# A change to a kernel

A Trainium2 kernel in Tile for eight cores. Each change is traced through the code before it is run; then its result is given, and at the end why.

## The inputs

From the reference program:

~~~python
kernel_name = 'mk_xattn_seq_d1_seqx_r8_48d724'
~~~

The reference program's inputs, by name, type and shape, before any split over the cores:

~~~text
x: bfloat16 [8, 256, 128]
ctx_768: bfloat16 [8, 1601, 96]
L0_xattn_wq1: bfloat16 [128, 1024]
L0_xattn_wk1: bfloat16 [128, 1024]
L0_xattn_wv1: bfloat16 [128, 1024]
L0_xattn_wo1: bfloat16 [1024, 128]
L0_xattn_bo1: bfloat16 [128]
L0_xattn_g1: bfloat16 [128]
L0_xattn_b1: bfloat16 [128]
L0_xattn_wq2: bfloat16 [128, 1024]
L0_xattn_wk2: bfloat16 [96, 1024]
L0_xattn_wv2: bfloat16 [96, 1024]
L0_xattn_wo2: bfloat16 [1024, 128]
L0_xattn_bo2: bfloat16 [128]
L0_xattn_g2: bfloat16 [128]
L0_xattn_b2: bfloat16 [128]
L0_xattn_w_ff1: bfloat16 [128, 1024]
L0_xattn_b_ff1: bfloat16 [1024]
L0_xattn_w_ff2: bfloat16 [512, 128]
L0_xattn_b_ff2: bfloat16 [128]
L0_xattn_g3: bfloat16 [128]
L0_xattn_b3: bfloat16 [128]
~~~

## The kernel

This version passes the check below.

~~~python
from concourse import bass, mybir
BF = mybir.dt.bfloat16
F32 = mybir.dt.float32
I32 = mybir.dt.int32
ACTF = mybir.ActivationFunctionType
OP = mybir.AluOpType
AX = mybir.AxisListType
ET = mybir.EngineType
ALL = ("core_a", "core_b", "hbm")
def input_shard_spec():
    return {"x": (ALL, None, None), "ctx_768": (ALL, None, None)}
def kernel(tc, ins, outs):
    nc = tc.nc
    out = outs[0]
    W = {k[len("L0_xattn_"):]: v for k, v in ins.items() if k.startswith("L0_xattn_")}
    x_d = ins["x"][0, :, :]
    c_d = ins["ctx_768"][0, :, :]
    with (
        tc.sbuf_pool(name="const", bufs=1) as cp,
        tc.sbuf_pool(name="work", bufs=3) as wp,
    ):
        def ct(shape, dt, name):
            return cp.tile(shape, dt, name=name)
        x_sb = ct([128, 2, 128], BF, "x_sb")
        vt1 = ct([2, 128], BF, "vt1")
        vt = ct([128, 128], BF, "vt")
        ident = ct([128, 128], BF, "ident")
        zw = ct([128, 512], BF, "zw")
        wq1 = ct([128, 1024], BF, "wq1")
        wk1 = ct([128, 1024], BF, "wk1")
        wv1 = ct([128, 1024], BF, "wv1")
        wv2 = ct([96, 1024], BF, "wv2")
        wo1 = ct([128, 8, 128], BF, "wo1")
        wo2 = ct([128, 8, 128], BF, "wo2")
        wf1 = ct([128, 1024], BF, "wf1")
        wf2 = ct([128, 4, 128], BF, "wf2")
        cst = ct([128, 13, 96], BF, "cst")
        ones = ct([128, 1], F32, "ones")
        neg_half = ct([128, 2], F32, "neg_half")
        vcol1 = ct([128, 2], F32, "vcol1")
        vcol = ct([128, 15], F32, "vcol")
        rall = ct([128, 2, 2, 16], F32, "rall")
        hT = ct([128, 256], BF, "hT")
        qT1 = ct([128, 8, 256], BF, "qT1")
        kT1 = ct([128, 8, 256], BF, "kT1")
        v1 = ct([128, 2, 16, 65], BF, "v1")
        condT = ct([96, 13, 124], BF, "condT")
        wqT = ct([128, 8, 128], BF, "wqT")
        wkT = ct([128, 8, 96], BF, "wkT")
        A = ct([128, 16, 96], BF, "A")
        V2 = ct([128, 13, 16, 65], BF, "V2")
        x1 = ct([128, 2, 128], F32, "x1")
        x2 = ct([128, 2, 128], F32, "x2")
        h2T = ct([128, 2, 128], BF, "h2T")
        h3T = ct([128, 2, 128], BF, "h3T")
        QT = ct([96, 2, 16, 128], BF, "QT")
        oT = ct([128, 2, 8, 128], BF, "oT")
        y = ct([128, 2, 128], BF, "y")
        every = ct([128, 8, 256], BF, "every")
        on_s = [ct([128, 1024], BF, f"on_s{t}") for t in range(2)]
        on_x = [ct([128, 1024], BF, f"on_x{t}") for t in range(2)]
        gg0 = ct([128, 512], F32, "gg0")
        as0 = ct([128, 512], F32, "as0")
        ge0 = ct([128, 512], F32, "ge0")
        ge1 = ct([128, 512], F32, "ge1")
        Av = A[:].rearrange("p (a b) c -> p a b c", b=2)
        nc.sync.dma_start(out=x_sb[:], in_=x_d.rearrange("(p t) d -> p t d", t=2))
        h0, h1 = slice(0, 512), slice(512, 1024)
        nc.sync.dma_start(out=wq1[:, h0], in_=W["wq1"][:, h0])
        nc.sync.dma_start(out=wk1[:, h0], in_=W["wk1"][:, h0])
        nc.sync.dma_start(out=vt1[0:1, :], in_=W["g1"][:].unsqueeze(0))
        nc.sync.dma_start(out=vt1[1:2, :], in_=W["b1"][:].unsqueeze(0))
        nc.sync.dma_start(out=cst[0:123, :, :], in_=c_d[0:1599, :].rearrange("(p c) d -> p c d", c=13))
        nc.sync.dma_start(out=cst[123:124, 0:2, :], in_=c_d[1599:1601, :].unsqueeze(0))
        nc.sync.dma_start(out=wq1[:, h1], in_=W["wq1"][:, h1])
        nc.sync.dma_start(out=wk1[:, h1], in_=W["wk1"][:, h1])
        nc.sync.dma_start(out=wv1[:], in_=W["wv1"][:, :])
        nc.sync.dma_start_transpose(out=wkT[:], in_=W["wk2"][:, :])
        nc.sync.dma_start_transpose(out=wqT[:], in_=W["wq2"][:, :])
        nc.sync.dma_start(out=wo1[:], in_=W["wo1"][:, :].rearrange("(c p) d -> p c d", p=128))
        nc.sync.dma_start(out=wv2[:], in_=W["wv2"][:, :])
        nc.sync.dma_start(out=wo2[:], in_=W["wo2"][:, :].rearrange("(c p) d -> p c d", p=128))
        nc.sync.dma_start(out=wf1[:], in_=W["w_ff1"][:, :])
        nc.sync.dma_start(out=wf2[:], in_=W["w_ff2"][:, :].rearrange("(c p) d -> p c d", p=128))
        nc.vector.memset(zw[:], 0.0)
        nc.gpsimd.memset(neg_half[:], -0.5)
        nc.gpsimd.memset(ident[:], 0.0)
        nc.gpsimd.affine_select(out=ident[:], in_=ident[:], compare_op=OP.not_equal, fill=1.0,
                                base=0, pattern=[[-1, 128]], channel_multiplier=1)
        nc.vector.memset(vt[:], 0.0)
        nc.gpsimd.memset(condT[:, 2:13, 123:124], 0.0)
        nc.gpsimd.memset(v1[:, :, :, 64:65], 1.0)
        nc.gpsimd.memset(ones[:], 1.0)
        def sel(r):
            return ident[:, r:r + 1].to_broadcast([128, 128])
        P = {}
        def tile_of(tag, shape, dt, name):
            return P[tag].tile(list(shape), dt, name=name, tag=tag)
        def acc(name, shape=(128, 512), dt=F32):
            return tile_of("acc", shape, dt, name)
        def misc(name, shape=(128, 512), dt=F32):
            return tile_of("misc", shape, dt, name)
        def sct(name, shape=(128, 2, 512), dt=F32):
            return tile_of("sc", shape, dt, name)
        def ccopy(eng, o, i):
            if eng == "a":
                nc.scalar.copy(o, i)
            else:
                nc.vector.tensor_copy(o, i)
        def ln_stats(src, mv):
            st = wp.tile([128, 6], F32, name="bnst")
            nc.vector.bn_stats(out=st[:], in_=src)
            nc.vector.bn_aggr(out=mv, in_=st[:])
        def ln_rstd(var, rs, n):
            ve = wp.tile([128, 2], F32, name="ve")
            nc.vector.tensor_scalar(out=ve[:, 0:n], in0=var, scalar1=1e-5, scalar2=None, op0=OP.add)
            nc.gpsimd.tensor_tensor(out=rs, in0=ve[:, 0:n], in1=neg_half[:, 0:n], op=OP.pow)
        def ln_norm(src, mean, rs):
            nrm = wp.tile([128, 128], BF, name="nrm")
            nc.vector.tensor_scalar(out=nrm[:], in0=src, scalar1=mean, scalar2=rs, op0=OP.subtract, op1=OP.mult)
            return nrm
        def ln_T(nrm, vc, hT_out, ptile):
            pt = ptile("pt", (128, 128), BF)
            nc.tensor.transpose(pt[:], nrm[:], ident[:])
            nc.vector.tensor_scalar(out=hT_out, in0=pt[:], scalar1=vc[:, 0:1], scalar2=vc[:, 1:2],
                                    op0=OP.mult, op1=OP.add)
        def ln_a(src):
            mv = wp.tile([128, 2], F32, name="mv")
            rs = wp.tile([128, 1], F32, name="rs")
            ln_stats(src, mv[:])
            ln_rstd(mv[:, 1:2], rs[:], 1)
            return src, mv, rs
        def ln_b(st, vc, hT_out, ptile):
            src, mv, rs = st
            nrm = ln_norm(src, mv[:, 0:1], rs[:])
            ln_T(nrm, vc, hT_out, ptile)
        def cond_T(c0, n, rows, eng, ptile):
            pc = ptile("pc", (96, 1024), BF)
            for i in range(n):
                nc.tensor.transpose(pc[:, i * 124:i * 124 + rows], cst[0:rows, c0 + i, :], ident[0:rows, 0:rows])
            ccopy(eng, condT[:, c0:c0 + n, 0:rows], pc[:, 0:n * 124].rearrange("p (a b) -> p a b", b=124)[:, :, 0:rows])
        v2_done = set()
        def v2_chunk(j, c, eng, ptile):
            pb = ptile("pv2")
            nc.tensor.matmul(pb[0:124, :], lhsT=condT[:, c, :], rhs=wv2[:, j * 512:(j + 1) * 512], start=True, stop=True)
            ccopy(eng, V2[0:124, c, 8 * j:8 * j + 8, 0:64], pb[0:124, :].rearrange("p (h d) -> p h d", d=64))
            v2_done.add((j, c))
        def a_build(p0, par, eng, ptile):
            pa = ptile("pa")
            for i in range(4):
                nc.tensor.matmul(pa[:, i * 96:(i + 1) * 96], lhsT=wqT[par * 64:(par + 1) * 64, p0 + i, :],
                                 rhs=wkT[par * 64:(par + 1) * 64, p0 + i, :], start=True, stop=True)
            ccopy(eng, Av[:, p0:p0 + 4, par, :], pa[:, 0:384].rearrange("p (a c) -> p a c", c=96))
        def qk_proj(g, which, eng, ptile):
            w, dst = (wq1, qT1) if which == "q" else (wk1, kT1)
            pq = ptile("pqk")
            for i in range(2):
                nc.tensor.matmul(pq[:, i * 256:(i + 1) * 256], lhsT=w[:, (2 * g + i) * 128:(2 * g + i + 1) * 128], rhs=hT[:], start=True, stop=True)
            ccopy(eng, dst[:, 2 * g:2 * g + 2, :].rearrange("p a b -> p (a b)"), pq[:])
        def v1_proj(c, j, eng, ptile):
            pb = ptile("pv1")
            nc.tensor.matmul(pb[:], lhsT=hT[:, c * 128:(c + 1) * 128], rhs=wv1[:, j * 512:(j + 1) * 512], start=True, stop=True)
            ccopy(eng, v1[:, c, 8 * j:8 * j + 8, 0:64], pb[:].rearrange("p (h d) -> p h d", d=64))
        def self_scores(t, g, neg=None, warm=0):
            sc = sct("sc1")
            for _ in range(warm):
                nc.tensor.matmul(sc[:, 0, :], lhsT=zw[:, 0:128], rhs=zw[:], start=True, stop=True)
            scv = sc[:].rearrange("p b (c a q) -> p b c a q", c=2, a=2)
            for c in range(2):
                for i in range(2):
                    p = 2 * g + i
                    for par in range(2):
                        sl = slice(par * 64, par * 64 + 64)
                        nc.tensor.matmul(scv[:, par, c, i, :], lhsT=kT1[sl, p, c * 128:(c + 1) * 128],
                                         rhs=qT1[sl, p, t * 128:(t + 1) * 128], start=True, stop=neg is None)
                        if neg is not None:
                            h = 2 * p + par
                            nc.tensor.matmul(scv[:, par, c, i, :], lhsT=neg["sel"][:, h:h + 1].to_broadcast([128, 128]),
                                             rhs=neg["mT"][:], start=False, stop=True)
            e1 = wp.tile([128, 2, 2, 2, 128], BF, name="e1", bufs=8)
            nc.scalar.activation(e1[:].rearrange("p a b c d -> p (a b c d)"), sc[:].rearrange("p a b -> p (a b)"), ACTF.Exp, scale=0.125)
            return e1
        def norm_out(ac, rr, on, g):
            acv = ac[:, 0:260].rearrange("p (h d) -> p h d", d=65)
            nc.vector.reciprocal(rr, acv[:, :, 64])
            nc.vector.tensor_tensor(out=on[:, g * 256:(g + 1) * 256].rearrange("p (h d) -> p h d", d=64), in0=acv[:, :, 0:64],
                                    in1=rr.unsqueeze(2).to_broadcast([128, 4, 64]), op=OP.mult)
        def self_pv(t, g, e1, on, ptile):
            ac = ptile("ac1")
            first = True
            for c in range(2):
                for i in range(2):
                    for par in range(2):
                        hh = 2 * i + par
                        nc.tensor.matmul(ac[:, hh * 65:(hh + 1) * 65], lhsT=e1[:, par, c, i, :], rhs=v1[:, c, 4 * g + hh, :],
                                         start=first, stop=(c == 1), skip_group_check=True)
                        first = False
            norm_out(ac, rall[:, 0, t, 4 * g:4 * g + 4], on, g)
        def o_T(on, t, i0, n, eng, ptile):
            po = ptile("po", (128, 1024), BF)
            for i in range(n):
                nc.tensor.transpose(po[:, i * 128:(i + 1) * 128], on[:, (i0 + i) * 128:(i0 + i + 1) * 128], ident[:])
            ccopy(eng, oT[:, t, i0:i0 + n, :].rearrange("p a b -> p (a b)"), po[:, 0:n * 128])
        def o_proj(ps, wo, t, i0, n, brow=None, xres=None):
            if brow is not None:
                nc.tensor.matmul(ps, lhsT=sel(brow), rhs=vt[:], start=True, stop=False)
            if xres is not None:
                nc.tensor.matmul(ps, lhsT=ident[:], rhs=xres, start=False, stop=False)
            for i in range(i0, i0 + n):
                nc.tensor.matmul(ps, lhsT=oT[:, t, i, :], rhs=wo[:, i, :], start=False, stop=(i == 7))
        def q2_proj(t, g, eng, ptile):
            pq = ptile("pq2")
            for i in range(4):
                nc.tensor.matmul(pq[0:96, i * 128:(i + 1) * 128], lhsT=A[:, 4 * g + i, :], rhs=h2T[:, t, :], start=True, stop=True)
            ccopy(eng, QT[:, t, 4 * g:4 * g + 4, :].rearrange("p a b -> p (a b)"), pq[0:96, :])
        def x_scores(items, neg=None):
            sc = sct("sc2")
            for i, (t, g, c) in enumerate(items):
                nc.tensor.matmul(sc[0:124, i, :], lhsT=condT[:, c, :], rhs=QT[:, t, 4 * g:4 * g + 4, :],
                                 start=True, stop=neg is None, skip_group_check=neg is not None)
                if neg is not None:
                    for hh in range(4):
                        h = 4 * g + hh
                        nc.tensor.matmul(sc[0:124, i, hh * 128:(hh + 1) * 128], lhsT=neg["sel"][:, h:h + 1].to_broadcast([128, 124]),
                                         rhs=neg["mT"][:], start=False, stop=True, skip_group_check=True)
            return sc
        def x_exp(sc, items):
            n = len(items)
            e2 = wp.tile([128, 2, 4, 128], BF, name="e2", bufs=16)
            nc.scalar.activation(e2[0:124, 0:n].rearrange("p a b c -> p (a b c)"), sc[0:124, 0:n, :].rearrange("p a b -> p (a b)"), ACTF.Exp, scale=0.125)
            return e2
        acs = {}
        def x_pv(e2, i, item, on):
            t, g, c = item
            if c == 0:
                acs[t, g] = acc("ac2")
            ac = acs[t, g]
            kk = 124 if c < 2 else 123
            for hh in range(4):
                nc.tensor.matmul(ac[:, hh * 65:(hh + 1) * 65], lhsT=e2[0:kk, i, hh, :], rhs=V2[0:kk, c, 4 * g + hh, :],
                                 start=(c == 0 and hh == 0), stop=(c == 12), skip_group_check=True)
            if c == 12:
                norm_out(ac, rall[:, 1, t, 4 * g:4 * g + 4], on, g)
        def ff1_bias(k, ps):
            for i in range(4):
                nc.tensor.matmul(ps[:, i * 128:(i + 1) * 128], lhsT=vt[:], rhs=sel(4 + 4 * k + i),
                                 start=(i == 0), stop=False, skip_group_check=True)
        def ff1_main(t, k, ps):
            for i in range(4):
                f = 4 * k + i
                nc.tensor.matmul(ps[:, i * 128:(i + 1) * 128], lhsT=wf1[:, f * 128:(f + 1) * 128], rhs=h3T[:, t, :],
                                 start=False, stop=True, skip_group_check=True)
        def ff2(t, a_src, ge, po):
            u = wp.tile([128, 4, 128], BF, name="u")
            nc.tensor.matmul(po, lhsT=sel(14), rhs=vt[:], start=True, stop=False)
            for hf in range(2):
                fs = slice(256 * hf, 256 * hf + 256)
                nc.vector.tensor_tensor(out=u[:, 2 * hf:2 * hf + 2, :].rearrange("p a b -> p (a b)"), in0=a_src[:, fs], in1=ge[:, fs], op=OP.mult)
                for i in range(2 * hf, 2 * hf + 2):
                    nc.tensor.matmul(po, lhsT=u[:, i, :], rhs=wf2[:, i, :], start=False, stop=(i == 3))
            nc.vector.tensor_tensor(out=y[:, t, :], in0=po, in1=x2[:, t, :], op=OP.add)
        with (
            tc.manual_schedule(engines={ET.PE, ET.Activation, ET.DVE, ET.Pool}),
            tc.psum_pool(name="sc", bufs=2) as P["sc"],
            tc.psum_pool(name="acc", bufs=2) as P["acc"],
            tc.psum_pool(name="misc", bufs=2) as P["misc"],
        ):
            wt = sct("warm")
            for i in range(8):
                nc.tensor.matmul(wt[:, 0, :], lhsT=zw[:, 0:128], rhs=zw[:], start=True, stop=True)
            mv1 = ct([128, 2, 2], F32, "mv1")
            rs1 = ct([128, 2], F32, "rs1")
            for t in range(2):
                ln_stats(x_sb[:, t, :], mv1[:, t, :])
            ln_rstd(mv1[:, :, 1], rs1[:], 2)
            nrm1 = [ln_norm(x_sb[:, t, :], mv1[:, t, 0:1], rs1[:, t:t + 1]) for t in range(2)]
            nc.gpsimd.memset(V2[:, :, :, 64:65], 1.0)
            for i, n in enumerate(["g2", "b2", "bo1"]):
                r = {"g2": 0, "b2": 1, "bo1": 12}[n]
                nc.gpsimd.dma_start(out=vt[r:r + 1, :], in_=W[n][:].unsqueeze(0))
            nc.gpsimd.dma_start(out=vt[4:12, :], in_=W["b_ff1"][:].rearrange("(a b) -> a b", b=128))
            for r, n in ((2, "g3"), (3, "b3"), (13, "bo2"), (14, "b_ff2")):
                nc.gpsimd.dma_start(out=vt[r:r + 1, :], in_=W[n][:].unsqueeze(0))
            pv = misc("pv", (128, 128), BF)
            nc.tensor.transpose(pv[:, 0:2], vt1[:], ident[0:2, 0:2])
            nc.vector.tensor_copy(vcol1[:], pv[:, 0:2])
            ln_T(nrm1[0], vcol1, hT[:, 0:128], misc)
            ln_T(nrm1[1], vcol1, hT[:, 128:256], misc)
            v2q = [(j, c) for j in range(2) for c in range(13)]
            def v2(eng, ptile=misc, n=1):
                for _ in range(n):
                    if v2q:
                        v2_chunk(*v2q.pop(0), eng, ptile)
            e = {}
            qk_proj(0, "q", "a", misc)
            qk_proj(0, "k", "v", misc)
            cond_T(0, 2, 124, "v", acc)
            cond_T(2, 8, 123, "v", acc)
            qk_proj(1, "q", "a", misc)
            e[0, 0] = self_scores(0, 0)
            qk_proj(1, "k", "v", misc)
            qk_proj(2, "q", "a", acc)
            qk_proj(2, "k", "v", acc)
            e[0, 1] = self_scores(0, 1)
            v1_proj(0, 0, "v", misc)
            qk_proj(3, "q", "a", misc)
            qk_proj(3, "k", "v", acc)
            e[0, 2] = self_scores(0, 2)
            v1_proj(1, 0, "v", acc)
            cond_T(10, 3, 123, "a", misc)
            v1_proj(0, 1, "v", misc)
            e[0, 3] = self_scores(0, 3)
            self_pv(0, 0, e[0, 0], on_s[0], acc)
            v1_proj(1, 1, "v", misc)
            e[1, 0] = self_scores(1, 0)
            self_pv(0, 1, e[0, 1], on_s[0], acc)
            a_build(0, 0, "a", misc)
            self_pv(0, 2, e[0, 2], on_s[0], acc)
            e[1, 1] = self_scores(1, 1)
            o_T(on_s[0], 0, 0, 6, "v", misc)
            self_pv(0, 3, e[0, 3], on_s[0], acc)
            ps1 = acc("ps1")
            o_proj(ps1[:, 0:128], wo1, 0, 0, 6, 12, x_sb[:, 0, :])
            a_build(0, 1, "a", misc)
            e[1, 2] = self_scores(1, 2)
            o_T(on_s[0], 0, 6, 2, "v", misc)
            o_proj(ps1[:, 0:128], wo1, 0, 6, 2)
            st = ln_a(ps1[:, 0:128])
            pvc = misc("pvc", (128, 128), BF)
            nc.tensor.transpose(pvc[:, 0:15], vt[0:15, :], ident[0:15, 0:15])
            nc.vector.tensor_copy(vcol[:], pvc[:, 0:15])
            e[1, 3] = self_scores(1, 3)
            a_build(4, 0, "v", misc)
            v2("a")
            v2("v")
            v2("a")
            src, mv, rs = st
            nrm = ln_norm(src, mv[:, 0:1], rs[:])
            ln_T(nrm, vcol[:, 0:2], h2T[:, 0, :], acc)
            pq = misc("pq2")
            for i in range(4):
                nc.tensor.matmul(pq[0:96, i * 128:(i + 1) * 128], lhsT=A[:, i, :], rhs=h2T[:, 0, :], start=True, stop=True)
            qv = QT[:, 0, 0:4, :].rearrange("p a b -> p (a b)")
            nc.scalar.copy(qv[:, 0:256], pq[0:96, 0:256])
            nc.vector.tensor_copy(qv[:, 256:512], pq[0:96, 256:512])
            self_pv(1, 0, e[1, 0], on_s[1], acc)
            nc.vector.tensor_copy(x1[:, 0, :], ps1[:, 0:128])
            items = [(t, g, c) for t in range(2) for g in range(4) for c in range(13)]
            steps = [items[0:1]] + [items[i:i + 2] for i in range(1, 103, 2)] + [items[103:104]]
            scs = {}
            scs[0] = x_scores(steps[0])
            scs[1] = x_scores(steps[1])
            a_build(4, 1, "v", misc)
            q2_proj(0, 1, "v", misc)
            F = {}
            def add(step, f, *a):
                F.setdefault(step, []).append(lambda: f(*a))
            for s in range(0, 13):
                add(s, v2, "v")
            for s in range(13, 26):
                add(s, v2, "v")
            for g in (2, 3):
                add(g * 2, q2_proj, 0, g, "v", misc)
            for g in range(1, 4):
                add(2 * g, self_pv, 1, g, e[1, g], on_s[1], misc)
            add(9, o_T, on_s[1], 1, 0, 8, "v", misc)
            def b_oproj():
                ps = misc("ps1")
                o_proj(ps[:, 0:128], wo1, 1, 0, 8, 12, x_sb[:, 1, :])
                nc.vector.tensor_copy(x1[:, 1, :], ps[:, 0:128])
            add(11, b_oproj)
            lnst = {}
            def lna(key, src):
                lnst[key] = ln_a(src)
            def lnn(key):
                src, mv, rs = lnst[key]
                lnst[key] = ln_norm(src, mv[:, 0:1], rs[:])
            def lnt(key, vc, o):
                ln_T(lnst[key], vc, o, misc)
            add(12, lna, "b2", x1[:, 1, :])
            add(13, lnn, "b2")
            add(14, lnt, "b2", vcol[:, 0:2], h2T[:, 1, :])
            for g in range(4):
                add(15 + 2 * g, q2_proj, 1, g, "v", misc)
            add(28, o_T, on_x[0], 0, 0, 8, "v", misc)
            def a_oproj():
                ps = misc("ps2")
                o_proj(ps[:, 0:128], wo2, 0, 0, 8, 13)
                nc.vector.tensor_tensor(out=x2[:, 0, :], in0=ps[:, 0:128], in1=x1[:, 0, :], op=OP.add)
            add(30, a_oproj)
            add(31, lna, "a3", x2[:, 0, :])
            add(32, lnn, "a3")
            add(33, lnt, "a3", vcol[:, 2:4], h3T[:, 0, :])
            def a_ff1(k, dst):
                ps = misc("pf")
                ff1_bias(k, ps)
                ff1_main(0, k, ps)
                nc.vector.tensor_copy(dst[:], ps[:])
            add(34, a_ff1, 1, gg0)
            add(36, a_ff1, 0, as0)
            for g in range(3):
                add(35 + 7 * g, o_T, on_x[1], 1, 2 * g, 2, "v", misc)
            pend = []
            v2_old = set(v2_done)
            nst = len(steps)
            for s in range(nst):
                if s == 0:
                    e2 = x_exp(scs.pop(0), steps[0])
                    scs[2] = x_scores(steps[2])
                else:
                    e2 = x_exp(scs.pop(s), steps[s])
                    if s + 2 < nst:
                        scs[s + 2] = x_scores(steps[s + 2])
                for i, it in enumerate(steps[s]):
                    pend.append((e2, i, it))
                n = 0
                while pend and n < 4 and (pend[0][2][1] // 2, pend[0][2][2]) in v2_old:
                    a = pend.pop(0)
                    x_pv(*a, on_x[a[2][0]])
                    n += 1
                v2_old = set(v2_done)
                for f in F.get(s, ()):
                    f()
            assert not pend and not v2q
            big_a = sct("tail_a")
            big_b = sct("tail_b")
            po = big_a[:, 0, 0:128]
            o_proj(po, wo2, 1, 0, 6, 13)
            ff1_bias(1, big_b[:, 0, :])
            ff1_bias(0, big_b[:, 1, :])
            nc.scalar.activation(ge0[:], gg0[:], ACTF.Gelu)
            o_T(on_x[1], 1, 6, 2, "v", misc)
            o_proj(po, wo2, 1, 6, 2)
            nc.vector.tensor_tensor(out=x2[:, 1, :], in0=po, in1=x1[:, 1, :], op=OP.add)
            st = ln_a(x2[:, 1, :])
            ln_b(st, vcol[:, 2:4], h3T[:, 1, :], acc)
            ff1_main(1, 1, big_b[:, 0, :])
            ff1_main(1, 0, big_b[:, 1, :])
            for hf in range(2):
                fs = slice(256 * hf, 256 * hf + 256)
                nc.scalar.activation(ge1[:, fs], big_b[:, 0, fs], ACTF.Gelu)
            pff = misc("pff")
            ff2(0, as0[:], ge0[:], pff[:, 0:128])
            pff = misc("pff")
            ff2(1, big_b[:, 1, :], ge1[:], pff[:, 0:128])
            yf = y[:].rearrange("p a b -> p (a b)")
            with tc.collective(replica_groups=[list(range(8))], shared_outs=[every[:]], sems=1) as cc:
                (recv,) = cc.sems
                cc.remote_dma_broadcast_einops(every[:], yf, remote_sem=recv, repeat="R p f -> S p R f")
                cc.wait_inc(recv, 16, acquire=[every[:]])
        nc.sync.dma_start(out=out[:, :, :].rearrange("r (p t) d -> p r (t d)", t=2), in_=every[:])
~~~

## The check

Each version is built for the chip and then run in the instruction-level simulator with its race detector on. The run must end, and the outputs must be finite and agree with the reference within bounds. A version can fail by a data race, a semaphore race, a deadlock, NaN or inf, wrong values, a read of memory that it has not written, or a refusal by the build. The simulator fills memory that was never written with NaN and refuses most reads of bytes that still belong to an earlier tile. Tile gives a tile its slot at its first write; tiles of one tag take their slots in the order in which the code first writes them, while other ready work may be reordered; a deadlock over slots is found when the kernel is built.

## Change 1, to the kernel above

~~~diff
--- before.py
+++ after.py
@@ -119,9 +119,12 @@
             nrm = wp.tile([128, 128], BF, name="nrm")
             nc.vector.tensor_scalar(out=nrm[:], in0=src, scalar1=mean, scalar2=rs, op0=OP.subtract, op1=OP.mult)
             return nrm
-        def ln_T(nrm, vc, hT_out, ptile):
+        def ln_T(nrm, vc, hT_out, ptile, eng="v"):
             pt = ptile("pt", (128, 128), BF)
             nc.tensor.transpose(pt[:], nrm[:], ident[:])
+            if eng == "a":
+                nc.scalar.activation(hT_out, pt[:], ACTF.Identity, bias=vc[:, 1:2], scale=vc[:, 0:1])
+                return
             nc.vector.tensor_scalar(out=hT_out, in0=pt[:], scalar1=vc[:, 0:1], scalar2=vc[:, 1:2],
                                     op0=OP.mult, op1=OP.add)
         def ln_a(src):
@@ -134,11 +137,16 @@
             src, mv, rs = st
             nrm = ln_norm(src, mv[:, 0:1], rs[:])
             ln_T(nrm, vc, hT_out, ptile)
-        def cond_T(c0, n, rows, eng, ptile):
+        def cond_T(c0, n, eng, ptile):
             pc = ptile("pc", (96, 1024), BF)
             for i in range(n):
+                rows = 124 if c0 + i < 2 else 123
                 nc.tensor.transpose(pc[:, i * 124:i * 124 + rows], cst[0:rows, c0 + i, :], ident[0:rows, 0:rows])
-            ccopy(eng, condT[:, c0:c0 + n, 0:rows], pc[:, 0:n * 124].rearrange("p (a b) -> p a b", b=124)[:, :, 0:rows])
+            pcv = pc[:, 0:n * 124].rearrange("p (a b) -> p a b", b=124)
+            if c0 < 2:
+                ccopy(eng, condT[:, c0:2, :], pcv[:, 0:2 - c0, :])
+            c1 = max(c0, 2)
+            ccopy(eng, condT[:, c1:c0 + n, 0:123], pcv[:, c1 - c0:n, 0:123])
         v2_done = set()
         def v2_chunk(j, c, eng, ptile):
             pb = ptile("pv2")
@@ -213,8 +221,12 @@
             for i in range(4):
                 nc.tensor.matmul(pq[0:96, i * 128:(i + 1) * 128], lhsT=A[:, 4 * g + i, :], rhs=h2T[:, t, :], start=True, stop=True)
             ccopy(eng, QT[:, t, 4 * g:4 * g + 4, :].rearrange("p a b -> p (a b)"), pq[0:96, :])
-        def x_scores(items, neg=None):
-            sc = sct("sc2")
+        def dummies(sc, n):
+            for _ in range(n):
+                nc.tensor.matmul(sc[:, 1, :], lhsT=zw[:, 0:128], rhs=zw[:], start=True, stop=True)
+        def x_scores(items, neg=None, sc=None):
+            if sc is None:
+                sc = sct("sc2")
             for i, (t, g, c) in enumerate(items):
                 nc.tensor.matmul(sc[0:124, i, :], lhsT=condT[:, c, :], rhs=QT[:, t, 4 * g:4 * g + 4, :],
                                  start=True, stop=neg is None, skip_group_check=neg is not None)
@@ -285,57 +297,55 @@
             nc.tensor.transpose(pv[:, 0:2], vt1[:], ident[0:2, 0:2])
             nc.vector.tensor_copy(vcol1[:], pv[:, 0:2])
             ln_T(nrm1[0], vcol1, hT[:, 0:128], misc)
-            ln_T(nrm1[1], vcol1, hT[:, 128:256], misc)
+            ln_T(nrm1[1], vcol1, hT[:, 128:256], misc, "a")
             v2q = [(j, c) for j in range(2) for c in range(13)]
             def v2(eng, ptile=misc, n=1):
                 for _ in range(n):
                     if v2q:
                         v2_chunk(*v2q.pop(0), eng, ptile)
             e = {}
-            qk_proj(0, "q", "a", misc)
-            qk_proj(0, "k", "v", misc)
-            cond_T(0, 2, 124, "v", acc)
-            cond_T(2, 8, 123, "v", acc)
+            qk_proj(0, "q", "a", acc)
+            qk_proj(0, "k", "v", acc)
             qk_proj(1, "q", "a", misc)
+            qk_proj(1, "k", "v", misc)
             e[0, 0] = self_scores(0, 0)
-            qk_proj(1, "k", "v", misc)
-            qk_proj(2, "q", "a", acc)
+            qk_proj(2, "q", "v", acc)
             qk_proj(2, "k", "v", acc)
             e[0, 1] = self_scores(0, 1)
-            v1_proj(0, 0, "v", misc)
             qk_proj(3, "q", "a", misc)
-            qk_proj(3, "k", "v", acc)
+            qk_proj(3, "k", "v", misc)
+            v1_proj(0, 0, "v", acc)
             e[0, 2] = self_scores(0, 2)
             v1_proj(1, 0, "v", acc)
-            cond_T(10, 3, 123, "a", misc)
+            e[0, 3] = self_scores(0, 3)
             v1_proj(0, 1, "v", misc)
-            e[0, 3] = self_scores(0, 3)
             self_pv(0, 0, e[0, 0], on_s[0], acc)
-            v1_proj(1, 1, "v", misc)
+            v1_proj(1, 1, "a", misc)
+            self_pv(0, 1, e[0, 1], on_s[0], acc)
+            cond_T(0, 8, "a", misc)
+            self_pv(0, 2, e[0, 2], on_s[0], acc)
             e[1, 0] = self_scores(1, 0)
-            self_pv(0, 1, e[0, 1], on_s[0], acc)
-            a_build(0, 0, "a", misc)
-            self_pv(0, 2, e[0, 2], on_s[0], acc)
+            self_pv(0, 3, e[0, 3], on_s[0], acc)
+            cond_T(8, 5, "a", misc)
+            o_T(on_s[0], 0, 0, 6, "v", misc)
             e[1, 1] = self_scores(1, 1)
-            o_T(on_s[0], 0, 0, 6, "v", misc)
-            self_pv(0, 3, e[0, 3], on_s[0], acc)
             ps1 = acc("ps1")
-            o_proj(ps1[:, 0:128], wo1, 0, 0, 6, 12, x_sb[:, 0, :])
+            o_proj(ps1[:, 0:128], wo1, 0, 0, 0, 12, x_sb[:, 0, :])
+            o_T(on_s[0], 0, 6, 2, "v", misc)
+            o_proj(ps1[:, 0:128], wo1, 0, 0, 8)
+            st = ln_a(ps1[:, 0:128])
+            a_build(0, 0, "v", misc)
             a_build(0, 1, "a", misc)
             e[1, 2] = self_scores(1, 2)
-            o_T(on_s[0], 0, 6, 2, "v", misc)
-            o_proj(ps1[:, 0:128], wo1, 0, 6, 2)
-            st = ln_a(ps1[:, 0:128])
             pvc = misc("pvc", (128, 128), BF)
             nc.tensor.transpose(pvc[:, 0:15], vt[0:15, :], ident[0:15, 0:15])
             nc.vector.tensor_copy(vcol[:], pvc[:, 0:15])
-            e[1, 3] = self_scores(1, 3)
-            a_build(4, 0, "v", misc)
-            v2("a")
-            v2("v")
-            v2("a")
             src, mv, rs = st
             nrm = ln_norm(src, mv[:, 0:1], rs[:])
+            v2("a")
+            e[1, 3] = self_scores(1, 3)
+            scw = sct("scw")
+            dummies(scw, 2)
             ln_T(nrm, vcol[:, 0:2], h2T[:, 0, :], acc)
             pq = misc("pq2")
             for i in range(4):
@@ -343,12 +353,13 @@
             qv = QT[:, 0, 0:4, :].rearrange("p a b -> p (a b)")
             nc.scalar.copy(qv[:, 0:256], pq[0:96, 0:256])
             nc.vector.tensor_copy(qv[:, 256:512], pq[0:96, 256:512])
+            a_build(4, 0, "v", misc)
             self_pv(1, 0, e[1, 0], on_s[1], acc)
             nc.vector.tensor_copy(x1[:, 0, :], ps1[:, 0:128])
             items = [(t, g, c) for t in range(2) for g in range(4) for c in range(13)]
             steps = [items[0:1]] + [items[i:i + 2] for i in range(1, 103, 2)] + [items[103:104]]
             scs = {}
-            scs[0] = x_scores(steps[0])
+            scs[0] = x_scores(steps[0], sc=scw)
             scs[1] = x_scores(steps[1])
             a_build(4, 1, "v", misc)
             q2_proj(0, 1, "v", misc)
~~~

### Trace

1. The diff, hunk by hunk.
 - `ln_T` gains `eng`; "a" sends the affine to ScalarE, from PSUM tile `pt` to `hT_out`.
 - `cond_T` loses `rows`, computes it per chunk, and copies `pc` to `condT` in up to two pieces.
 - `dummies` writes bank 1 of an "sc" tile; `x_scores` may take an existing `sc`.
 - The schedule before the loop is reordered: `qk_proj`, `cond_T`, `a_build`, `v1_proj`, tags acc/misc/sc. `o_proj` on `ps1` is split as `0, 0` and `0, 8`. Three `v2` calls become one. `scw` is added.
 - `a_build(4, 0)` moves after `qv`; `scs[0]` uses `scw`.

2. `ln_T` on ScalarE: `bias=vc[:, 1:2], scale=vc[:, 0:1]` are [128,1] fp32 SBUF columns of `vcol1`. The Trainium skill's ScalarE page gives out = func(scale·in + bias) with per-partition pointer operands and PSUM input. Column 0 is g1 and column 1 is b1, the same roles as in the VectorE form. `vcol1` is copied before the call, so this closes.

3. Does `cond_T` cover all of `condT`? For (0, 8): chunks 0 and 1 take 124 rows, chunks 2..7 take 123. `pc` is 1024 bf16 = 2048 bytes, and 8·124 = 992 fits. The first copy covers `condT[:, 0:2, :]`, the second `condT[:, 2:8, 0:123]` from `pcv[:, 2:8, 0:123]`. A 123-wide transpose zeroes one half-word at column 123 of its own chunk, by the skill's PSUM page; that column is not copied. For (8, 5): `c1` = 8, chunks 8..12, 123 rows. Column 123 of chunks 2..12 comes from the Pool memset. The `cst` rows read (123, or 124 for chunks 0 and 1) are the ones loaded. Complete.

4. `scw`: `dummies(scw, 2)` writes bank 1 from the zeroed `zw`. `x_scores(steps[0], sc=scw)` has one item, so it writes `sc[0:124, 0, :]`, and `x_exp` reads only `0:1`. Slots: `scw` follows e[1,2]'s and e[1,3]'s tiles and takes the first; `scs[1]` takes e[1,3]'s after its Exp; `scs[2]` comes after step 0's Exp in the code. No cycle.

5. `ps1`: the first call issues the bias with `start=True` and the residual, with `range(0, 0)` empty; the second adds i = 0..7, `stop` at 7. Both `o_T` calls (0..5 and 6..7) precede it, as do the four `self_pv(0, g)`. With two acc slots, `ps1` holds one while `pt` and then `ac1` use the other; `x1` is copied before any `ac2`. Each other acc or misc tile is evacuated in its own helper, so no tile waits on an instruction placed behind it.

6. First uses after the reorder. All `qk_proj` for g precede `self_scores(·, g)`. `v1_proj` 0/0 and 1/0 precede `self_pv(0, 0)`; halves 0/1 and 1/1 precede `self_pv(0, 2)`. `a_build(0, 0)` and `(0, 1)` precede the `pq2` matmuls; `a_build(4, 0)` and `(4, 1)` precede the step-4 `q2_proj(0, 2)`. `cond_T` precedes `v2("a")`. No missing writer here.

7. The removed `v2` calls: does the paced loop still meet its fixed steps? The gate is `(pend[0][2][1] // 2, pend[0][2][2]) in v2_old`, and `v2_old = set(v2_done)` runs before the step's `F` functions. With N chunks before the loop, step 0 sees N, and step s ≥ 1 sees N + s − 1. Chunk order is j = 0, c = 0..12, then j = 1. The steps have produced 1 + 2s items after step s, and at most 4 leave per step.

8. Old count, N = 3, availability s + 2. Step 1 has popped 3; step 11 has popped 13. Steps 12, 13, 14 reach 17, 21, 25. Step 15 sees 17 chunks (j=1, c 0..3) and reaches 29; step 16 reaches 31; then one per step, to 39 at step 24. Steps 25..28 give 43, 47, 51, 55.

9. New count, N = 1, availability s.
 - Step 0 pops c=0. Step 1 sees one chunk and cannot pop c=1. Step 2 has popped 2, and step 13 has popped 13.
 - Steps 14, 15, 16 reach 17, 21, 25. Step 17 sees j=1, c 0..3 and reaches 29; step 18 reaches 31; step 19 reaches 32; one per step then gives 39 at step 26.
 - Step 27 gives 43, step 28 gives 47, step 29 gives 51, step 30 gives 55.

10. What reads at a fixed step? `add(28, o_T, on_x[0], 0, 0, 8, "v", misc)` transposes all 1024 columns of `on_x[0]`. Columns 768:1024 are written only by `norm_out` for (0, 3), called when c == 12, which is item 3·13 + 12 = 51. At step 28 only items 0..46 have been popped. Item 51 leaves in step 30. The old count had popped item 51 in step 28, before the `F` functions ran.

11. Does anything reorder or fill this? The transposes are in the code before the `norm_out` write, so that write can only be held back behind the reading transposes; PE is manually scheduled in code order. `on_x[0]` is a `const` tile with `bufs=1`, and no memset touches it. Thus six-eighths of it is valid and `on_x[0][:, 768:1024]` has never been written. The transposes for i = 6, 7 read those bytes on every schedule.

12. Remaining places. `pend` at its longest holds 14 items after step 13's additions, 7 or 8 e2 tiles against `bufs=16`. Total v2 calls are 1 + 26 for 26 chunks. `on_x[1]` group 0 is done by item 64, popped in step 33, before step 35. The assertion finds `pend` empty, since four per step overtakes two.

13. Weighing: the edits at the helpers close, and no slot cycle appears at build. The certain fault is the step-28 `o_T` reading the fourth group of `on_x[0]`, two steps before its only writer. The simulator holds NaN there, which would otherwise travel through `oT`, `ps2` and `x2` to the output, but the unwritten read comes first. The forecast is a read of never-written memory.

Verdict before the run: it reads memory that it has not written, or goes out of bounds (chance of passing: 3 in 100).

### Result

The version produced NaN or inf.

~~~text
concourse.bass_interp.WorkerFailure: Worker process crashed during simulation: 1 (exit code 1), 2 (exit code 1), 3 (exit code 1), 4 (exit code 1), 5 (exit code 1), 6 (exit code 1), 7 (exit code 1), 8 (exit code 1)
Worker 1 raised bass_rust.NonfiniteError: po_1050 has 32768 nan elements, 25%
(The other workers' errors are in this exception's `raised`, and on stderr.)
~~~

## Trying a fix

Step 10 of the trace found this: po_1050 is the `po` of the step-28 `o_T(on_x[0], ...)`. Its 32768 NaN elements, 25% of 128·1024, are the transposes of `on_x[0][:, 768:1024]`. The read must follow item 51.

~~~diff
--- before.py
+++ after.py
@@ -394,5 +394,5 @@
             for g in range(4):
                 add(15 + 2 * g, q2_proj, 1, g, "v", misc)
-            add(28, o_T, on_x[0], 0, 0, 8, "v", misc)
+            add(29, o_T, on_x[0], 0, 0, 8, "v", misc)
             def a_oproj():
                 ps = misc("ps2")
~~~

Counting pops by the gate gives 38 after step 25, since one pop is enabled per new chunk, then 42, 46, 50 and 54 after steps 26 to 29. Item 51 and its `norm_out` therefore precede the step-29 functions, and `a_oproj` still follows in step 30. The `on_x[1]` transposes keep their margin, and the `misc` tile is still emptied in its helper. The main risk is a later fault that the NaN hid. Chance of passing: 91 in 100.

The patched version passed the check.

The run confirms that step 29 is late enough for the `o_T` of `on_x[0]`; the patched version was not run on a chip. The patch cures the fault: the transposes follow the `norm_out` of item 51. It gives up one of the two steps between this `o_T` and `a_oproj`. A second `v2` call in one early step could instead advance the pops; no run tested that. The step number stays fixed, so a further chunk of delay would need another recount.

## Why change 1 failed

The rule is from the code: program order decides which write a read sees, and a read of a tile with no write before it finds never-written memory or bytes that still belong to an earlier tile. Only `norm_out` for (0, 3) writes columns 768:1024 of `on_x[0]`.

The trace has the popping counts wrong. The step that pops item 12 goes on to items 13, 14 and 15, whose chunks are already made. With one chunk made before the loop, popped items run 12 at step 12, 16 at 13, 28 at 16, 30 at 17, 31 at 18, 38 at 25, 42 at 26, 46 at 27, 50 at 28 and 54 at 29. Item 51 leaves in step 29.

In the first kernel three chunks were made before the loop. Items 2 to 56 were popped two steps sooner, and item 51 left in step 27, one step ahead of the `o_T`. That one step was all the margin that the read had.

On a chip the transposes would take stale SBUF bytes as four heads' output, so the result would be wrong (not run).

The trace in hindsight. The trace reached the real cause. Steps 9 and 10 decided it, but their counts, and those of step 8, are false: step 13 of the loop reaches 16 popped items, not 13, and step 26 reaches 42, not 39. By loop step 28, 50 items are popped, not 47. Item 51 is one step late, and not the two of the trace's step 13; in the first kernel it left in step 27, not 28.

Step 13 is false in "the unwritten read comes first": the message reports no refused read, but NaN in `po`, the output of the transposes.

Step 12 is false in "at its longest holds 14 items": at loop step 13, 27 items are added and 12 popped, so 15 wait before that step's pops, in 8 `e2` tiles; its bound of 16 buffers still holds. Its item 64 leaves in step 32, not 33, which is still before step 35.

Step 5 is loose in "evacuated in its own helper": `pv`, `pvc` and the first `pq2` tile are copied out by lines that stand beside their writers and not in a helper. No tile waits on an instruction placed behind it, as the step says.

The other fixed reads hold: those of groups 0, 1 and 2 of `on_x[1]` at steps 35, 42 and 49 follow items 64, 77 and 90, popped in steps 32, 39 and 45. The patched version leaves them in place.

To carry over. When a change removes producer calls ahead of a loop whose consumers sit at fixed step numbers, recount the step at which each consumer's last writer runs. A margin of one step, as here, is lost when the producer falls two steps behind.
